# A change to a kernel

A Trainium2 kernel in Tile for eight cores. Each change is traced through the code before it is run; then its result is given, and at the end why.

## The inputs

From the reference program:

~~~python
kernel_name = 'mk_seq_postln_d1_jaxref_r4_1978d0'
~~~

The reference program's inputs, by name, type and shape, before any split over the cores:

~~~text
L0_attn_x: bfloat16 [4, 1024, 256]
L0_attn_Wq: bfloat16 [256, 256]
L0_attn_Wk: bfloat16 [256, 256]
L0_attn_Wv: bfloat16 [256, 256]
L0_attn_Wfc: bfloat16 [256, 256]
L0_ffn_router_weight: bfloat16 [32, 256]
L0_ffn_router_bias: bfloat16 [32]
L0_ffn_gate_w: bfloat16 [32, 128, 256]
L0_ffn_up_w: bfloat16 [32, 128, 256]
L0_ffn_down_w: bfloat16 [32, 256, 128]
L0_ffn_shared_gate_w: bfloat16 [256, 256]
L0_ffn_shared_up_w: bfloat16 [256, 256]
L0_ffn_shared_down_w: bfloat16 [256, 256]
~~~

## The kernel

This version passes the check below. Parts that the changes do not touch are left out, as marked.

~~~python
import concourse.bass as bass
from concourse import mybir
from concourse.masks import make_identity
BF = mybir.dt.bfloat16
F32 = mybir.dt.float32
F16 = mybir.dt.float16
I32 = mybir.dt.int32
AF = mybir.ActivationFunctionType
OP = mybir.AluOpType
AX = mybir.AxisListType
def input_shard_spec():
    return {"L0_attn_x": (("core_a", "core_b"), "hbm", None)}
def layernorm(nc, sm, h, out, mag, tag, nb=4):
    st = sm.tile([128, nb, 6], F32, name="st" + tag)
    mv = sm.tile([128, nb, 2], F32, name="mv" + tag)
    for j in range(nb):
        nc.vector.bn_stats(out=st[:, j, :], in_=h(j))
    for j in range(nb):
        nc.vector.bn_aggr(out=mv[:, j, :], in_=st[:, j, :])
    ve = sm.tile([128, nb], F32, name="ve" + tag)
    nc.vector.tensor_scalar(out=ve[:], in0=mv[:, :, 1], scalar1=1e-5, scalar2=None, op0=OP.add)
    rs = sm.tile([128, nb], F32, name="rs" + tag)
    nc.gpsimd.tensor_tensor(out=rs[:], in0=ve[:], in1=mag[:, 0:nb], op=OP.pow)
    nm = sm.tile([128, nb], F32, name="nm" + tag)
# ... lines 25 to 31 left out
def kernel(tc, ins, outs):
    nc = tc.nc
    out = outs[0]
    V, A, G, PE = nc.vector, nc.scalar, nc.gpsimd, nc.tensor
# ... lines 36 to 39 left out
    with tc.sbuf_pool(name="sb", bufs=1) as sb, tc.sbuf_pool(name="sm", bufs=1) as sm, \
            tc.tile_pool(name="dr", bufs=1, space=bass.MemoryType.DRAM) as dr, tc.sbuf_pool(name="wk", bufs=3) as wk:
        abp = tc.sbuf_pool(name="ab", bufs=1)
        ab = abp.__enter__()
        xp_ = ab.tile([128, 4, 256], BF, name="xp_")
        wq = ab.tile([128, 2, 256], BF, name="wq")
        wkk = ab.tile([128, 2, 256], BF, name="wkk")
        wv = ab.tile([128, 2, 256], BF, name="wv")
        rb1 = sm.tile([128, 32], BF, name="rb1")
        A.dma_start(out=xp_[:], in_=x.rearrange("(j p) c -> p j c", p=128))
        nc.sync.dma_start(out=wq[:], in_=ins["L0_attn_Wq"][:, :].rearrange("(b p) c -> p b c", p=128))
        A.dma_start(out=wkk[:], in_=ins["L0_attn_Wk"][:, :].rearrange("(b p) c -> p b c", p=128))
        nc.sync.dma_start(out=wv[:], in_=ins["L0_attn_Wv"][:, :].rearrange("(b p) c -> p b c", p=128))
        A.dma_start(out=rb1[:], in_=ins["L0_ffn_router_bias"][:].unsqueeze(0).to_broadcast([128, 32]))
        xT = sb.tile([128, 2, 512], BF, name="xT")
        WqkT = ab.tile([128, 2, 512], BF, name="WqkT")
        WvP = ab.tile([128, 2, 16, 2, 16], BF, name="WvP")
        WfT = ab.tile([128, 2, 256], BF, name="WfT")
        WrT = sb.tile([128, 2, 32], BF, name="WrT")
        sgT = sb.tile([128, 2, 256], BF, name="sgT")
        suT = sb.tile([128, 2, 256], BF, name="suT")
        sdT = sb.tile([128, 2, 256], BF, name="sdT")
        GT = sb.tile([128, 2, 4096], BF, name="GT")
        UT = sb.tile([128, 2, 4096], BF, name="UT")
        DT = sb.tile([128, 8192], BF, name="DT")
# ... lines 65 to 76 left out
        idb = sb.tile([128, 128], BF, name="idb")
        make_identity(nc, idb[:])
        pi = sm.tile([128, 1], I32, name="pi")
        G.iota(pi[:], pattern=[[0, 1]], base=0, channel_multiplier=1)
        WfP = ab.tile([128, 2, 16, 256], BF, name="WfP")
        G.memset(WfP[:].rearrange("p a b c -> p (a b c)").bitcast(F32), 0.0)
        wz = ab.tile([128, 512], BF, name="wz")
        V.memset(wz[:], 0.0)
        mag = sm.tile([128, 4], F32, name="mag")
        V.memset(mag[:], -0.5)
        dum = sm.tile([128, 4], F32, name="dum")
        A.activation(dum[:], mag[:], AF.Exp)
        idh = sb.tile([128, 128], F16, name="idh")
        V.tensor_copy(idh[:], idb[:])
        pb = sm.tile([128, 2], I32, name="pb")
        V.tensor_single_scalar(out=pb[:, 0:1], in_=pi[:], scalar=1, op=OP.bitwise_and)
        V.tensor_single_scalar(out=pb[:, 1:2], in_=pi[:], scalar=16, op=OP.bitwise_and)
        mo = sm.tile([128, 2], F32, name="mo")
        ms = sm.tile([128, 2], F32, name="ms")
        V.tensor_copy(mo[:, 1:2], pb[:, 0:1])
        rcol = sm.tile([128, 1], F32, name="rcol")
        pr = sm.tile([128, 1], I32, name="pr")
        V.tensor_single_scalar(out=pr[:], in_=pi[:], scalar=31, op=OP.bitwise_and)
        V.tensor_scalar(out=rcol[:], in0=pr[:], scalar1=1.0, scalar2=None, op0=OP.add)
        V.tensor_scalar(out=ms[:, 1:2], in0=pb[:, 1:2], scalar1=0.0625, scalar2=None, op0=OP.mult)
        V.tensor_scalar(out=mo[:, 0:1], in0=mo[:, 1:2], scalar1=-1.0, scalar2=1.0, op0=OP.mult, op1=OP.add)
        V.tensor_scalar(out=ms[:, 0:1], in0=ms[:, 1:2], scalar1=-1.0, scalar2=1.0, op0=OP.mult, op1=OP.add)
        wfd = dr.tile([256, 256], BF, name="wfd")
        G.dma_start(out=wfd[:, :].rearrange("(k p) o -> p k o", p=128), in_=WfT[:])
# ... lines 106 to 109 left out
        ng = sm.tile([128, 32], I32, name="ng")
        G.iota(ng[:], pattern=[[1, 32]], base=0, channel_multiplier=0)
        nidx = sm.tile([128, 32], F32, name="nidx")
        G.tensor_scalar(out=nidx[:], in0=ng[:], scalar1=-1e-30, scalar2=None, op0=OP.mult)
        io32 = sm.tile([32, 32], F32, name="io32")
        G.tensor_copy(io32[:], ng[0:32, :])
        ecol = sm.tile([32, 1], F16, name="ecol")
        G.tensor_copy(ecol[:], pi[0:32, :])
        tri = sm.tile([128, 128], F16, name="tri")
        G.memset(tri[:], 1.0)
        G.affine_select(out=tri[:], in_=tri[:], pattern=[[1, 128]], compare_op=OP.is_ge, fill=0.0, base=0,
                        channel_multiplier=-1)
        onm = sm.tile([128, 128], F16, name="onm")
        G.memset(onm[:], 1.0)
        s4 = sm.tile([32, 1], F32, name="s4")
        G.tensor_scalar(out=s4[:], in0=pi[0:32, :], scalar1=3.5, scalar2=None, op0=OP.is_lt)
        adc = sm.tile([32, 1], F32, name="adc")
        G.tensor_scalar(out=adc[:], in0=pi[0:32, :], scalar1=-1.0 / 64, scalar2=None, op0=OP.mult)
        s4m = sm.tile([32, 1], F32, name="s4m")
        G.tensor_scalar(out=s4m[:], in0=pi[0:32, :], scalar1=1.0, scalar2=-1000.0, op0=OP.add, op1=OP.mult)
        G.tensor_tensor(out=s4m[:], in0=s4m[:], in1=s4[:], op=OP.mult)
        G.tensor_tensor(out=adc[:], in0=adc[:], in1=s4m[:], op=OP.add)
        adr = sm.tile([32, 32], F32, name="adr")
        G.tensor_scalar(out=adr[:], in0=ng[0:32, :], scalar1=-1.0 / 64, scalar2=None, op0=OP.mult)
        for e in range(4):
            G.memset(adr[:, e:e + 1], -e / 64 - 1000.0 * (e + 1))
        ior = sm.tile([128, 32], F16, name="ior")
        G.tensor_scalar(out=ior[:], in0=ng[:], scalar1=1.0, scalar2=None, op0=OP.add)
        on1 = sm.tile([128, 1], F16, name="on1")
        G.memset(on1[:], 1.0)
        rb = sm.tile([128, 32], F32, name="rb")
        G.tensor_scalar(out=rb[:], in0=rb1[:], scalar1=0.5, scalar2=None, op0=OP.add)
        gs = sm.tile([128, 4, 8], F32, name="gs")
        G.memset(gs[:].rearrange("p j g -> p (j g)"), -1e30)
        x1h = sb.tile([128, 4, 256], F16, name="x1h")
        x1T = sb.tile([128, 2, 512], F16, name="x1T")
        with tc.psum_pool(name="pa", bufs=1) as pa:
            def bank(shape, dt, name, b):
                return pa.tile(shape, dt, tag=name, name=name, offset=2048 * b)
# ... lines 149 to 151 left out
            ET = mybir.EngineType
            with tc.manual_schedule(engines={ET.PE, ET.DVE, ET.Activation}):
# ... lines 154 to 175 left out
                QKp = ab.tile([128, 4, 2, 16, 2, 16], F16, name="QKp")
                QKT = ab.tile([128, 4, 2, 32, 16], F16, name="QKT")
                K2 = ab.tile([128, 4, 16, 16], F16, name="K2")
                VT = ab.tile([128, 64, 2, 16], F16, name="VT")
                V2 = ab.tile([128, 64, 32], F16, name="V2")
                P = ab.tile([128, 2, 4, 8, 16], F16, name="P")
                Pn = ab.tile([128, 2, 4, 8, 16], F16, name="Pn")
                PT = ab.tile([128, 2, 4, 4, 32], F16, name="PT")
                at = ab.tile([128, 16, 4, 4, 4], F16, name="at")
                xc = xT[:].rearrange("p k (b c n) -> p k c b n", c=4, n=16)
                S = [None, None]
                rz = [None, None]
                def evac(T):
                    for o in range(2):
                        dst = QKp[:, T, :, :, o, :].rearrange("p a h d -> p (a h) d")
                        src = qk[T][:].rearrange("p (n d) -> p n d", d=16)
                        if T == 0 and o == 1:
                            V.tensor_scalar(out=dst, in0=src, scalar1=mo[:, o:o + 1], scalar2=None, op0=OP.mult)
                        else:
                            A.activation(dst, src, AF.Copy, scale=mo[:, o:o + 1])
                def turn(T):
                    V.transpose(QKT[:, T].rearrange("p a i h -> p a h i"),
                                QKp[:, T].rearrange("p a h o d -> p a h (o d)"))
                def pairs(T):
                    kv = QKT[:, T:T + 2, 1].rearrange("p T (i o) h -> p T i o h", o=2)
                    V.tensor_tensor(out=K2[:, T:T + 2], in0=kv[:, :, :, 0], in1=kv[:, :, :, 1], op=OP.add)
                def scores(hf):
                    S[hf] = bank([128, 4, 512], F32, f"S{hf}", 4 * hf)
                    for Tl in range(2):
                        T = 2 * hf + Tl
# ... lines 206 to 216 left out
                def view(hf):
                    return S[hf][:, :, 0:128].rearrange("p j (q t) -> p j q t", t=16)
                def rowmax(hf):
                    m = wk.tile([128, 4, 8], F16, tag="m", name="m")
                    V.tensor_reduce(out=m[:], in_=view(hf), axis=AX.X, op=OP.max, negate=True)
                    for j in range(4):
                        PE.matmul(S[hf][:, j, 0:128], lhsT=idh[:], rhs=m[:, j].unsqueeze(2).to_broadcast([128, 8, 16]),
                                  start=False, stop=True, skip_group_check=True)
                def rowsum(hf):
                    z = wk.tile([128, 4, 8], F32, tag="z", name="z")
                    V.tensor_reduce(out=z[:], in_=P[:, hf], axis=AX.X, op=OP.add)
                    rz[hf] = wk.tile([128, 4, 8], F32, tag="rz", name="rz")
                    V.reciprocal(rz[hf][:], z[:])
                def norm(hf):
                    V.tensor_tensor(out=Pn[:, hf], in0=P[:, hf],
                                    in1=rz[hf][:].unsqueeze(3).to_broadcast([128, 4, 8, 16]), op=OP.mult)
                    V.transpose(PT[:, hf], Pn[:, hf].rearrange("p j (q s) t -> p j q (s t)", s=2))
                def turn_v(hf):
                    V.transpose(V2[:].rearrange("p (b T) n -> p b T n", T=4)[:, :, 2 * hf:2 * hf + 2],
                                VT[:].rearrange("p (b T) s t -> p b T (s t)", T=4)[:, :, 2 * hf:2 * hf + 2])
                def attend(hf):
                    O = bank([128, 4, 512], F32, f"O{hf}", 4 * hf)
                    for Tl in range(2):
                        T = 2 * hf + Tl
# ... lines 241 to 252 left out
                def keep(hf, O):
                    for Tl in range(2):
                        A.copy(at[:, :, :, :, 2 * hf + Tl].rearrange("p h c n -> p c n h"),
                               O[:, :, 64 * Tl:64 * Tl + 64].rearrange("p c (n h) -> p c n h", h=16))
# ... lines 257 to 265 left out
                for t in range(16):
                    for k in range(2):
                        for c in range(4):
                            PE.matmul(vv[t // 4][32 * c:32 * c + 32, t % 4, :],
                                      lhsT=WvP[:, k, t].rearrange("p o d -> p (o d)"), rhs=xc[:, k, c], start=(k == 0),
                                      stop=(k == 1), tile_position=(0, 32 * c), skip_group_check=True)
                    if t % 4 == 3:
                        src = vv[t // 4][:].rearrange("p t (j s n) -> p t j s n", s=2, n=16)
                        dst = VT[:].rearrange("p (j n) s t -> p t j s n", n=16)
                        for s2 in range(2):
                            A.activation(dst[:, t - 3:t + 1, :, s2], src[:, :, :, s2], AF.Copy,
                                         scale=ms[:, s2:s2 + 1])
                evac(2)
                scores(0)
                rowmax(0)
                A.activation(P[:, 0], view(0), AF.Exp, scale=0.25)
                evac(3)
                turn_v(0)
# ... lines 284 to 292 left out
                rowmax(1)
                A.activation(P[:, 1], view(1), AF.Exp, scale=0.25)
                A.activation(dum[:], P[:, 1, 0, 0, 0:4], AF.Silu)
                rowsum(1)
                norm(1)
                F = [bank([128, 256], F32, f"F{j}", j) for j in range(4)]
                for j in range(4):
                    for k in range(2):
                        PE.matmul(F[j][:, 128 * k:128 * k + 128], lhsT=xT[:, k, 128 * j:128 * j + 128], rhs=idb[:],
                                  start=(k == 0), stop=False, skip_group_check=True)
                O1 = attend(1)
                keep(1, O1)
                av = at[:].rearrange("p h c n T -> p h (c n T)")
                for h in range(16):
                    for s2 in range(2):
                        for j in range(4):
                            pj = slice(32 * j, 32 * j + 32)
                            PE.matmul(F[j][64 * s2:64 * s2 + 64, :], lhsT=av[pj, h, :], rhs=WfP[pj, s2, h, :],
                                      start=False, stop=(h == 15), tile_position=(32 * j, 64 * s2),
                                      skip_group_check=True)
                wn = bank([128, 512], F32, "wn", 5)
                for _ in range(14):
                    PE.matmul(wn[:], lhsT=xT[:, 0, 0:128], rhs=xT[:, 0, :], start=True, stop=True)
            layernorm(nc, sm, lambda j: F[j][:], x1h, mag, "a")
            abp.__exit__(None, None, None)
            mop = tc.sbuf_pool(name="mo", bufs=1, reuse_waits="tile")
            mo_ = mop.__enter__()
            NS, NF = 11, 3
            hdc = mo_.tile([128, 2, 4, 128], F16, name="hdc")
            G.memset(hdc[:].rearrange("p t s r -> p (t s r)").bitcast(F32), 0.0)
            GTv = GT[:].rearrange("p k (e i) -> p k e i", i=128)
            UTv = UT[:].rearrange("p k (e i) -> p k e i", i=128)
            DTv = DT[:].rearrange("p (e h) -> p e h", h=256)
            y = [bank([128, 2, 256], F32, f"y{h}", 4 + h) for h in range(2)]
            def gate_up(n, gl, ul):
                g = bank([128, 512], F32, f"g{n}", 2 + n % 2)
                u = bank([128, 512], F32, f"u{n}", 6 + n % 2)
                for k in range(2):
                    PE.matmul(g[:], lhsT=gl(k), rhs=x1T[:, k], start=(k == 0), stop=(k == 1))
                for k in range(2):
                    PE.matmul(u[:], lhsT=ul(k), rhs=x1T[:, k], start=(k == 0), stop=(k == 1))
                return g, u
            def static(n, gl, ul, name):
                g, u = gate_up(n, gl, ul)
                sl = wk.tile([128, 512], F16, tag="sl", name="sl")
                A.activation(sl[:], g[:], AF.Silu)
                uc = wk.tile([128, 512], F16, tag="uc", name="uc")
                A.copy(uc[:], u[:])
                hd = sm.tile([128, 512], F16, name=name)
                G.tensor_tensor(out=hd[:], in0=sl[:], in1=uc[:], op=OP.mult)
                return hd
            def shared(n):
                cs = slice(128 * n, 128 * n + 128)
                return static(n, lambda k: sgT[:, k, cs], lambda k: suT[:, k, cs], f"hs{n}")
            def first(n):
                return static(2 + n, lambda k: GTv[:, k, n, :], lambda k: UTv[:, k, n, :], f"hf{n}")
            def down(hw, rhs, halves=(0, 1), last=False):
                for h in halves:
                    for j in range(2):
                        c0 = 128 * (2 * h + j if len(halves) == 2 else j)
                        PE.matmul(y[h][:, j, :], lhsT=hw[:, c0:c0 + 128], rhs=rhs, start=False, stop=last,
                                  skip_group_check=True)
            def numbers(t, a, n):
                _, evs = nc.values_load_multi_w_load_instructions(
                    t[0:1, bass.ds(a, n)], engines=(ET.PE,), min_val=0, max_val=31,
                    skip_runtime_bounds_check_because="the list holds expert numbers")
                return [bass.ds(ev, 1) for ev in evs]
            def dense(n, e, d=""):
                g, u = gate_up(n, lambda k: GTv[:, k, e, :], lambda k: UTv[:, k, e, :])
                sl = wk.tile([128, 512], F16, tag="sl" + d, name="sl")
                A.activation(sl[:], g[:], AF.Silu)
                hd = wk.tile([128, 512], F16, tag="hd" + d, name="hd")
                V.tensor_tensor(out=hd[:], in0=sl[:], in1=u[:], op=OP.mult)
                return hd
            def weigh(hd, i, src, d=""):
                if src is None:
                    b = i % 2 if isinstance(i, int) else 0
                    wb = bank([128, 512], F32, f"wbd{i if isinstance(i, int) else 'i'}", b)
                    PE.matmul(wb[:], lhsT=ohm[:, bass.ds(i, 1)].to_broadcast([32, 128]), rhs=wT[:], start=True, stop=True)
                    src = wb[:]
                hw = wk.tile([128, 512], F16, tag="hw" + d, name="hw")
                V.tensor_tensor(out=hw[:], in0=hd[:], in1=src, op=OP.mult)
                return hw
            with tc.manual_schedule(engines={ET.PE, ET.DVE, ET.Activation}):
                xp = [bank([128, 512], F16, f"xp{k}", 6 + k) for k in range(2)]
                for k in range(2):
                    for j in range(4):
                        PE.transpose(xp[k][:, 128 * j:128 * j + 128], x1h[:, j, 128 * k:128 * k + 128], idh[:])
                V.tensor_copy(x1T[:, 0], xp[0][:])
                A.copy(x1T[:, 1], xp[1][:])
                L = bank([128, 4, 32], F32, "L", 0)
                for k in range(2):
                    for j in range(4):
                        PE.matmul(L[:, j, :], lhsT=x1T[:, k, 128 * j:128 * j + 128], rhs=WrT[:, k, :],
                                  start=(k == 0 and j == 0), stop=(k == 1), skip_group_check=True)
                th = sm.tile([128, 4, 32], F32, name="th")
                A.activation(th[:], L[:], AF.Tanh, scale=0.5)
                for h in range(2):
                    for j in range(2):
                        PE.matmul(y[h][:, j, :], lhsT=idh[:], rhs=x1h[:, 2 * h + j, :], start=(j == 0), stop=False,
                                  skip_group_check=True)
                hs = [shared(0), shared(1)]
                hf = [first(0), first(1)]
                down(hs[0], sdT[:, 0, :])
                sf = sm.tile([128, 4, 4, 8], F32, name="sf")
                sff = sf[:].rearrange("p j g e -> p j (g e)")
                V.scalar_tensor_tensor(out=sff, in0=th[:], scalar=0.5,
                                       in1=rb[:].unsqueeze(1).to_broadcast([128, 4, 32]), op0=OP.mult, op1=OP.add)
                g8 = sm.tile([128, 4, 4, 8], F32, name="g8")
                for j in range(4):
# ... lines 403 to 405 left out
                gt = sm.tile([128, 4, 8], F32, name="gt")
                for j in range(4):
                    V.max(out=gt[:, j, :], in_=gs[:, j, :])
                gm = sm.tile([128, 4, 4], F32, name="gm")
                V.tensor_tensor(out=gm[:], in0=gs[:, :, 0:4], in1=gt[:, :, 1:2].to_broadcast([128, 4, 4]), op=OP.is_ge)
                tm = sm.tile([128, 4, 4, 8], F32, name="tm")
                tmf = tm[:].rearrange("p j g e -> p j (g e)")
                V.tensor_tensor(out=tm[:], in0=sf[:], in1=gm[:].unsqueeze(3).to_broadcast([128, 4, 4, 8]), op=OP.mult)
                V.tensor_tensor(out=tmf, in0=tmf, in1=nidx[:].unsqueeze(1).to_broadcast([128, 4, 32]), op=OP.add)
                m8 = sm.tile([128, 4, 8], F32, name="m8")
                for j in range(4):
                    V.max(out=m8[:, j, :], in_=tmf[:, j, :])
                sel = sm.tile([128, 4, 32], F16, name="sel")
                V.tensor_tensor(out=sel[:], in0=tmf, in1=m8[:, :, 3:4].to_broadcast([128, 4, 32]), op=OP.is_ge)
                cl = bank([32, 128], F32, "cl", 1)
                for j in range(4):
# ... lines 422 to 426 left out
                sg = sm.tile([128, 4, 32], F32, name="sg")
                G.tensor_scalar(out=sg[:], in0=th[:], scalar1=0.5, scalar2=0.5, op0=OP.mult, op1=OP.add)
                w = sm.tile([128, 4, 32], F32, name="w")
                V.tensor_tensor(out=w[:], in0=sel[:], in1=sg[:], op=OP.mult)
                hf.append(first(2))
                krow = sm.tile([32, 32], F32, name="krow")
                V.tensor_tensor(out=krow[:], in0=cl[:, 0:32], in1=adr[:], op=OP.add)
                kcol = sm.tile([32, 1], F32, name="kcol")
                V.tensor_tensor(out=kcol[:], in0=cl[:, 32:33], in1=adc[:], op=OP.add)
                ws = sm.tile([128, 4], F32, name="ws")
                V.tensor_reduce(out=ws[:], in_=w[:], axis=AX.X, op=OP.add)
                pos = sm.tile([32, 1], F32, name="pos")
                jk = sm.tile([32, 3, 32], F32, name="jk")
# ... lines 440 to 442 left out
                ohp = sm.tile([32, 32], F16, name="ohp")
# ... lines 444 to 446 left out
                lst = sm.tile([1, 32], I32, name="lst")
                V.tensor_copy(lst[:], cl[0:1, 64:96])
                w16 = sm.tile([128, 4, 32], F16, name="w16")
# ... lines 450 to 458 left out
                wT = sb.tile([32, 512], F16, name="wT")
                A.copy(wT[:], wp[:])
                nd = sm.tile([32, 1], F32, name="nd")
                V.tensor_scalar(out=jk[:, 1], in0=krow[:], scalar1=32.4, scalar2=None, op0=OP.is_gt, op1=OP.add,
                                accum_out=nd[:])
                nn = sm.tile([32, 1], F32, name="nn")
                V.tensor_scalar(out=jk[:, 2], in0=krow[:], scalar1=0.4, scalar2=None, op0=OP.is_gt, op1=OP.add,
                                accum_out=nn[:])
                act = sm.tile([32, 1], F32, name="act")
                V.tensor_scalar(out=act[:], in0=kcol[:], scalar1=0.4, scalar2=None, op0=OP.is_gt)
                dd = sm.tile([32, 1], F32, name="dd")
                V.scalar_tensor_tensor(out=dd[:], in0=nn[:], scalar=-8.0, in1=nd[:], op0=OP.add, op1=OP.max)
                isd = sm.tile([32, 1], F32, name="isd")
                V.scalar_tensor_tensor(out=isd[:], in0=pos[:], scalar=dd[:, 0:1], in1=s4[:], op0=OP.is_lt, op1=OP.max)
                posc = sm.tile([32, 1], F32, name="posc")
                V.tensor_tensor(out=posc[:], in0=pos[:], in1=dd[:], op=OP.subtract)
                ohm = sm.tile([32, 32], F16, name="ohm")
                V.tensor_scalar(out=ohm[:], in0=io32[:], scalar1=pos[:, 0:1], scalar2=isd[:, 0:1], op0=OP.is_equal,
                                op1=OP.mult)
                rs = sm.tile([128, 4, 32], F16, name="rs")
                V.tensor_tensor(out=rs[:], in0=rk[:], in1=sel[:], op=OP.mult)
                ohc = sm.tile([32, 8], F16, name="ohc")
                V.tensor_scalar(out=ohc[:], in0=io32[:, 0:8], scalar1=posc[:, 0:1], scalar2=act[:, 0:1], op0=OP.is_equal,
                                op1=OP.mult)
                di = sm.tile([1, 1], I32, name="di")
                V.tensor_copy(di[:], dd[0:1, :])
                ohr = sm.tile([32, 8, 32], F16, name="ohr")
                G.tensor_copy(ohr[:], ohc[:].unsqueeze(2).to_broadcast([32, 8, 32]))
                hf3 = gate_up(5, lambda k: GTv[:, k, 3, :], lambda k: UTv[:, k, 3, :])
                sl3 = wk.tile([128, 512], F16, tag="sl", name="sl")
                A.activation(sl3[:], hf3[0][:], AF.Silu)
                wl = bank([32, 512], F32, "wl", 1)
                PE.matmul(wl[:], lhsT=ohm[:], rhs=wT[:], start=True, stop=True)
                wls = sb.tile([32, 512], F16, name="wls")
                A.copy(wls[:], wl[:])
                wld = dr.tile([32, 512], F16, name="wld")
                nc.sync.dma_start(out=wld[:, :], in_=wls[:])
                wbs = mo_.tile([128, NS + 4, 512], F16, name="wbs")
                for a, b, t in ((0, 2, 0), (2, 4, 2), (4, 6, 4), (28, 30, NS), (30, 32, NS + 2), (6, NS, 6)):
                    nc.sync.dma_start(out=wbs[:, t:t + b - a, :],
                                      in_=wld[a:b, :].unsqueeze(0).to_broadcast([128, b - a, 512]))
                rp = bank([32, 512], F16, "rp", 0)
                for j in range(4):
                    PE.transpose(rp[:, 128 * j:128 * j + 128], rs[:, j, :], idh[:])
                rT = sm.tile([32, 512], F16, name="rT")
                A.copy(rT[:], rp[:])
                uc3 = wk.tile([128, 512], F16, tag="uc", name="uc")
                A.copy(uc3[:], hf3[1][:])
                hf.append(sm.tile([128, 512], F16, name="hf3"))
                G.tensor_tensor(out=hf[3][:], in0=sl3[:], in1=uc3[:], op=OP.mult)
                ev = numbers(lst, 0, NS)
                D, hw, fw = [None] * NS, [None] * NS, [None] * 4
                WS = [mo_.tile([128, 512], F16, name=f"WS{t}") for t in range(2)]
                lh = [ohr[:, 4 * t:4 * t + 4].rearrange("p s r -> p (s r)") for t in range(2)]
                wbf = [mo_.tile([128, 512], F16, name=f"wbf{t}") for t in range(2)]
                def dense_gu(i):
                    D[i] = list(gate_up(6 + i, lambda k: GTv[:, k, ev[i], :], lambda k: UTv[:, k, ev[i], :]))
                    sl = wk.tile([128, 512], F16, tag="sl", name="sl")
                    A.activation(sl[:], D[i][0][:], AF.Silu)
                    D[i].append(sl)
                def dense_hd(i):
                    hd = mo_.tile([128, 512], F16, name=f"hd{i}")
                    V.tensor_tensor(out=hd[:], in0=D[i][2][:], in1=D[i][1][:], op=OP.mult)
                    D[i] = hd
                def dense_hw(i):
                    hw[i] = mo_.tile([128, 512], F16, name=f"hw{i}")
                    V.tensor_tensor(out=hw[i][:], in0=D[i][:], in1=wbs[:, i, :], op=OP.mult)
                def dense_down(i):
                    down(hw[i], DTv[:, ev[i], :])
                def weigh_static(n, eng):
                    fw[n] = sm.tile([128, 512], F16, name=f"fw{n}")
                    eng.tensor_tensor(out=fw[n][:], in0=hf[n][:], in1=wbs[:, NS + n, :], op=OP.mult)
                def map_weights(t):
                    wbc = bank([128, 512], F32, f"wbc{t}", 1)
                    PE.matmul(wbc[:], lhsT=lh[t], rhs=wT[:], start=True, stop=True)
                    A.copy(wbf[t][:], wbc[:])
                def map_ranks(t):
                    rbc = bank([128, 512], F32, f"rbc{t}", 1)
                    PE.matmul(rbc[:], lhsT=lh[t], rhs=rT[:], start=True, stop=True)
                    V.scalar_tensor_tensor(out=WS[t][:], in0=rbc[:], scalar=rcol[:, 0:1], in1=wbf[t][:],
                                           op0=OP.is_equal, op1=OP.mult)
                dense_gu(0)
                lc = bank([128, 64], F32, "lc", 0)
                PE.matmul(lc[0:1, 32:40], lhsT=ecol[:], rhs=ohc[:], start=True, stop=True, skip_group_check=True)
                for j in range(4):
                    PE.matmul(lc[:, 8 * j:8 * j + 8], lhsT=rT[:, 128 * j:128 * j + 128], rhs=ohc[:], start=(j == 0),
                              stop=True, skip_group_check=True)
                lsc = sm.tile([1, 8], I32, name="lsc")
                V.tensor_copy(lsc[:], lc[0:1, 32:40])
                Gc = mo_.tile([128, 4, 8, 32], F16, name="Gc")
                V.tensor_tensor(out=Gc[:].rearrange("p j s r -> p (j s) r"),
                                in0=lc[:, 0:32].unsqueeze(2).to_broadcast([128, 32, 32]),
                                in1=ior[:].unsqueeze(1).to_broadcast([128, 32, 32]), op=OP.is_equal)
                map_weights(0)
                dense_hd(0)
                dense_gu(1)
                dense_hd(1)
                xg = bank([128, 2, 256], F32, "xg", 0)
                for k in range(2):
                    for j in range(4):
                        PE.matmul(xg[:, k, :], lhsT=x1h[:, j, 128 * k:128 * k + 128],
                                  rhs=Gc[:, j].rearrange("p s r -> p (s r)"), start=(j == 0), stop=(j == 3),
                                  skip_group_check=True)
                xgT = mo_.tile([128, 2, 256], F16, name="xgT")
                A.copy(xgT[:], xg[:])
                down(hs[1], sdT[:, 1, :])
                dense_gu(2)
                dense_hd(2)
                map_weights(1)
                ec = numbers(lsc, 0, 8)
                dense_hw(0)
                gu = bank([128, 2, 256], F32, "gu", 0)
                def segments(a, b):
                    for s in range(a, b):
                        for z, W in enumerate((GTv, UTv)):
                            for k in range(2):
                                PE.matmul(gu[:, z, 32 * s:32 * s + 32], lhsT=W[:, k, ec[s], :],
                                          rhs=xgT[:, k, 32 * s:32 * s + 32], start=(k == 0), stop=(k == 1),
                                          skip_group_check=True)
                segments(0, 4)
                dense_down(0)
                segments(4, 8)
                dense_hw(1)
                slc = mo_.tile([128, 256], F16, name="slc")
                A.activation(slc[:], gu[:, 0, :], AF.Silu)
                for t in range(2):
                    for s in range(4):
                        c = slice(128 * t + 32 * s, 128 * t + 32 * s + 32)
                        V.tensor_tensor(out=hdc[:, t, s, 32 * s:32 * s + 32], in0=slc[:, c], in1=gu[:, 1, c], op=OP.mult)
                dense_hw(2)
                map_ranks(0)
                dense_down(1)
                map_ranks(1)
                for n in range(4):
                    weigh_static(n, V if n % 2 else G)
                dense_down(2)
                eo = bank([128, 2, 256], F32, "eo", 1)
                for t in range(2):
                    for s in range(4):
                        PE.matmul(eo[:, t, :], lhsT=hdc[:, t, s, :], rhs=DTv[:, ec[4 * t + s], :], start=(s == 0),
                                  stop=(s == 3), skip_group_check=True)
                eoh = mo_.tile([128, 2, 256], F16, name="eoh")
                A.copy(eoh[:], eo[:])
            def fill(h, last=False):
                for n in range(4):
                    down(fw[n][:, 256 * h:256 * h + 256], DTv[:, n, :], halves=(h,))
                for t in range(2):
                    down(WS[t][:, 256 * h:256 * h + 256], eoh[:, t, :], halves=(h,))
            tc.no_sync_barrier()
            cnt = nc.values_load(di[0:1, 0:1], min_val=0, max_val=28)
            with tc.If(cnt > NS):
                es = numbers(lst, NS, 2)
                hd = [dense(NS + 1 + z, es[z], "a") for z in range(2)]
                for z in range(2):
                    down(weigh(hd[z], NS + z, None, "a"), DTv[:, es[z], :])
            with tc.If(cnt > NS + 2):
                with tc.For_i(NS + 2, cnt, 1) as i:
                    e, = numbers(lst, i, 1)
                    down(weigh(dense(0, e, "b"), i, None, "b"), DTv[:, e, :])
            of = out[:, :, :].rearrange("a b c -> (a b) c").rearrange("(r j p) c -> j p r c", p=128, j=4)
            pieces = [(0, 2), (2, 1), (3, 1)]
            ob = [mo_.tile([128, n, 256], BF, name=f"ob{j}") for j, n in pieces]
            every = [mo_.tile([128, 8, n * 256], BF, name=f"every{j}") for j, n in pieces]
            st = sm.tile([128, 4, 6], F32, name="stb")
            mv = sm.tile([128, 4, 2], F32, name="mvb")
            ve = sm.tile([128, 4], F32, name="veb")
            rv = sm.tile([128, 4], F32, name="rvb")
            nm = sm.tile([128, 4], F32, name="nmb")
            def moments(j0, n):
                for j in range(j0, j0 + n):
                    V.bn_stats(out=st[:, j, :], in_=y[j // 2][:, j % 2, :])
                for j in range(j0, j0 + n):
                    V.bn_aggr(out=mv[:, j, :], in_=st[:, j, :])
                V.tensor_scalar(out=ve[:, j0:j0 + n], in0=mv[:, j0:j0 + n, 1], scalar1=1e-5, scalar2=None, op0=OP.add)
                G.tensor_tensor(out=rv[:, j0:j0 + n], in0=ve[:, j0:j0 + n], in1=mag[:, 0:n], op=OP.pow)
            with tc.collective(replica_groups=[list(range(8))], shared_outs=[e[:] for e in every], sems=3) as cc, \
                    tc.manual_schedule(engines={ET.PE, ET.DVE, ET.Activation}):
                def send(i):
                    j0, n = pieces[i]
                    cc.remote_dma_broadcast_einops(every[i][:], ob[i][:].rearrange("p j c -> p (j c)"),
                                                   remote_sem=cc.sems[i], repeat="R p f -> S p R f")
                    cc.wait_inc(cc.sems[i], 16, acquire=[every[i][:]])
                    ew = every[i][:].rearrange("p r (j c) -> p j r c", j=n)
                    for j in range(n):
                        eng = nc.scalar if j0 + j == 3 else nc.sync
                        eng.dma_start(out=of[j0 + j], in_=ew[:, j])
                def pair_down(p, js=(0, 1)):
                    h, i, hw_ = p
                    for j in js:
                        for z in range(2):
                            PE.matmul(y[h][:, j, :], lhsT=hw_[:, z, 128 * j:128 * j + 128], rhs=DTv[:, ev[i + z], :],
                                      start=False, stop=True, skip_group_check=True)
                prev = None
                NP = (NS - NF) // 2
                for h in range(2):
                    hs_ = slice(256 * h, 256 * h + 256)
                    for q in range(NP):
                        i = NF + 2 * q
                        g = bank([128, 2, 256], F32, f"gh{h}{q}", 2 + q % 2)
                        u = bank([128, 2, 256], F32, f"uh{h}{q}", 6 + q % 2)
                        for dst, W in ((g, GTv), (u, UTv)):
                            for z in range(2):
                                for k in range(2):
                                    PE.matmul(dst[:, z, :], lhsT=W[:, k, ev[i + z], :], rhs=x1T[:, k, hs_],
                                              start=(k == 0), stop=(k == 1), skip_group_check=True)
                        sl = wk.tile([128, 2, 256], F16, tag="sl", name="sl")
                        A.activation(sl[:], g[:], AF.Silu)
                        hd = wk.tile([128, 2, 256], F16, tag="hd", name="hd")
                        V.tensor_tensor(out=hd[:], in0=sl[:], in1=u[:], op=OP.mult)
                        hw_ = wk.tile([128, 2, 256], F16, tag="hw", name="hw")
                        V.tensor_tensor(out=hw_[:], in0=hd[:], in1=wbs[:, i:i + 2, hs_], op=OP.mult)
                        if q == (0 if h == 0 else NP - 1):
                            fill(h)
                        if prev is not None:
                            pair_down(prev)
                        prev = h, i, hw_
                        if h == 1 and q == 0:
                            moments(0, 2)
                        if h == 1 and q == 1:
                            V.scalar_tensor_tensor(out=nm[:, 0:2], in0=mv[:, 0:2, 0], scalar=-1.0, in1=rv[:, 0:2],
                                                   op0=OP.mult, op1=OP.mult)
                            for j in range(2):
                                A.activation(ob[0][:, j, :], y[0][:, j, :], AF.Identity, bias=nm[:, j:j + 1],
                                             scale=rv[:, j:j + 1])
                            send(0)
                for j in range(2):
                    pair_down(prev, (j,))
                    moments(2 + j, 1)
                for j in range(2):
                    V.tensor_scalar(out=ob[1 + j][:, 0, :], in0=y[1][:, j, :], scalar1=mv[:, 2 + j, 0:1],
                                    scalar2=rv[:, 2 + j:3 + j], op0=OP.subtract, op1=OP.mult)
                    send(1 + j)
        mop.__exit__(None, None, None)
~~~

## The check

Each version is built for the chip and then run in the instruction-level simulator with its race detector on. The run must end, and the outputs must be finite and agree with the reference within bounds. A version can fail by a data race, a semaphore race, a deadlock, NaN or inf, wrong values, a read of memory that it has not written, or a refusal by the build. The simulator fills memory that was never written with NaN and refuses most reads of bytes that still belong to an earlier tile. Tile gives a tile its slot at its first write; tiles of one tag take their slots in the order in which the code first writes them, while other ready work may be reordered; a deadlock over slots is found when the kernel is built.

## Change 1, to the kernel above

~~~diff
--- before.py
+++ after.py
@@ -318,8 +318,8 @@
             mop = tc.sbuf_pool(name="mo", bufs=1, reuse_waits="tile")
             mo_ = mop.__enter__()
             NS, NF = 11, 3
-            hdc = mo_.tile([128, 2, 4, 128], F16, name="hdc")
-            G.memset(hdc[:].rearrange("p t s r -> p (t s r)").bitcast(F32), 0.0)
+            hdc = mo_.tile([128, 2, 640], F16, name="hdc")
+            G.memset(hdc[:].rearrange("p t s -> p (t s)").bitcast(F32), 0.0)
             GTv = GT[:].rearrange("p k (e i) -> p k e i", i=128)
             UTv = UT[:].rearrange("p k (e i) -> p k e i", i=128)
             DTv = DT[:].rearrange("p (e h) -> p e h", h=256)
@@ -538,72 +538,7 @@
                     V.scalar_tensor_tensor(out=WS[t][:], in0=rbc[:], scalar=rcol[:, 0:1], in1=wbf[t][:],
                                            op0=OP.is_equal, op1=OP.mult)
                 dense_gu(0)
-                lc = bank([128, 64], F32, "lc", 0)
-                PE.matmul(lc[0:1, 32:40], lhsT=ecol[:], rhs=ohc[:], start=True, stop=True, skip_group_check=True)
-                for j in range(4):
-                    PE.matmul(lc[:, 8 * j:8 * j + 8], lhsT=rT[:, 128 * j:128 * j + 128], rhs=ohc[:], start=(j == 0),
-                              stop=True, skip_group_check=True)
-                lsc = sm.tile([1, 8], I32, name="lsc")
-                V.tensor_copy(lsc[:], lc[0:1, 32:40])
-                Gc = mo_.tile([128, 4, 8, 32], F16, name="Gc")
-                V.tensor_tensor(out=Gc[:].rearrange("p j s r -> p (j s) r"),
-                                in0=lc[:, 0:32].unsqueeze(2).to_broadcast([128, 32, 32]),
-                                in1=ior[:].unsqueeze(1).to_broadcast([128, 32, 32]), op=OP.is_equal)
-                map_weights(0)
-                dense_hd(0)
                 dense_gu(1)
-                dense_hd(1)
-                xg = bank([128, 2, 256], F32, "xg", 0)
-                for k in range(2):
-                    for j in range(4):
-                        PE.matmul(xg[:, k, :], lhsT=x1h[:, j, 128 * k:128 * k + 128],
-                                  rhs=Gc[:, j].rearrange("p s r -> p (s r)"), start=(j == 0), stop=(j == 3),
-                                  skip_group_check=True)
-                xgT = mo_.tile([128, 2, 256], F16, name="xgT")
-                A.copy(xgT[:], xg[:])
-                down(hs[1], sdT[:, 1, :])
-                dense_gu(2)
-                dense_hd(2)
-                map_weights(1)
-                ec = numbers(lsc, 0, 8)
-                dense_hw(0)
-                gu = bank([128, 2, 256], F32, "gu", 0)
-                def segments(a, b):
-                    for s in range(a, b):
-                        for z, W in enumerate((GTv, UTv)):
-                            for k in range(2):
-                                PE.matmul(gu[:, z, 32 * s:32 * s + 32], lhsT=W[:, k, ec[s], :],
-                                          rhs=xgT[:, k, 32 * s:32 * s + 32], start=(k == 0), stop=(k == 1),
-                                          skip_group_check=True)
-                segments(0, 4)
-                dense_down(0)
-                segments(4, 8)
-                dense_hw(1)
-                slc = mo_.tile([128, 256], F16, name="slc")
-                A.activation(slc[:], gu[:, 0, :], AF.Silu)
-                for t in range(2):
-                    for s in range(4):
-                        c = slice(128 * t + 32 * s, 128 * t + 32 * s + 32)
-                        V.tensor_tensor(out=hdc[:, t, s, 32 * s:32 * s + 32], in0=slc[:, c], in1=gu[:, 1, c], op=OP.mult)
-                dense_hw(2)
-                map_ranks(0)
-                dense_down(1)
-                map_ranks(1)
-                for n in range(4):
-                    weigh_static(n, V if n % 2 else G)
-                dense_down(2)
-                eo = bank([128, 2, 256], F32, "eo", 1)
-                for t in range(2):
-                    for s in range(4):
-                        PE.matmul(eo[:, t, :], lhsT=hdc[:, t, s, :], rhs=DTv[:, ec[4 * t + s], :], start=(s == 0),
-                                  stop=(s == 3), skip_group_check=True)
-                eoh = mo_.tile([128, 2, 256], F16, name="eoh")
-                A.copy(eoh[:], eo[:])
-            def fill(h, last=False):
-                for n in range(4):
-                    down(fw[n][:, 256 * h:256 * h + 256], DTv[:, n, :], halves=(h,))
-                for t in range(2):
-                    down(WS[t][:, 256 * h:256 * h + 256], eoh[:, t, :], halves=(h,))
             tc.no_sync_barrier()
             cnt = nc.values_load(di[0:1, 0:1], min_val=0, max_val=28)
             with tc.If(cnt > NS):
@@ -631,6 +566,11 @@
                     V.bn_aggr(out=mv[:, j, :], in_=st[:, j, :])
                 V.tensor_scalar(out=ve[:, j0:j0 + n], in0=mv[:, j0:j0 + n, 1], scalar1=1e-5, scalar2=None, op0=OP.add)
                 G.tensor_tensor(out=rv[:, j0:j0 + n], in0=ve[:, j0:j0 + n], in1=mag[:, 0:n], op=OP.pow)
+            def fill(h, ns, ts):
+                for n in ns:
+                    down(fw[n][:, 256 * h:256 * h + 256], DTv[:, n, :], halves=(h,))
+                for t in ts:
+                    down(WS[t][:, 256 * h:256 * h + 256], eoh[:, t, :], halves=(h,))
             with tc.collective(replica_groups=[list(range(8))], shared_outs=[e[:] for e in every], sems=3) as cc, \
                     tc.manual_schedule(engines={ET.PE, ET.DVE, ET.Activation}):
                 def send(i):
@@ -642,47 +582,124 @@
                     for j in range(n):
                         eng = nc.scalar if j0 + j == 3 else nc.sync
                         eng.dma_start(out=of[j0 + j], in_=ew[:, j])
-                def pair_down(p, js=(0, 1)):
-                    h, i, hw_ = p
+                NP = (NS - NF) // 2
+                pu, ph = {}, {}
+                def pair_gu(h, q):
+                    i, hs_ = NF + 2 * q, slice(256 * h, 256 * h + 256)
+                    g = bank([128, 2, 256], F32, f"gh{h}{q}", 2 + (q + 1) % 2)
+                    u = bank([128, 2, 256], F32, f"uh{h}{q}", 6 + (q + 1) % 2)
+                    for dst, W in ((g, GTv), (u, UTv)):
+                        for z in range(2):
+                            for k in range(2):
+                                PE.matmul(dst[:, z, :], lhsT=W[:, k, ev[i + z], :], rhs=x1T[:, k, hs_],
+                                          start=(k == 0), stop=(k == 1), skip_group_check=True)
+                    sl = wk.tile([128, 2, 256], F16, tag="sl", name="sl")
+                    A.activation(sl[:], g[:], AF.Silu)
+                    pu[h, q] = u, sl
+                def pair_hw(h, q):
+                    i, hs_ = NF + 2 * q, slice(256 * h, 256 * h + 256)
+                    u, sl = pu[h, q]
+                    hd = wk.tile([128, 2, 256], F16, tag="hd", name="hd")
+                    V.tensor_tensor(out=hd[:], in0=sl[:], in1=u[:], op=OP.mult)
+                    ph[h, q] = wk.tile([128, 2, 256], F16, tag="hw", name="hw")
+                    V.tensor_tensor(out=ph[h, q][:], in0=hd[:], in1=wbs[:, i:i + 2, hs_], op=OP.mult)
+                def pair_down(h, q, js=(0, 1)):
                     for j in js:
                         for z in range(2):
-                            PE.matmul(y[h][:, j, :], lhsT=hw_[:, z, 128 * j:128 * j + 128], rhs=DTv[:, ev[i + z], :],
-                                      start=False, stop=True, skip_group_check=True)
-                prev = None
-                NP = (NS - NF) // 2
-                for h in range(2):
-                    hs_ = slice(256 * h, 256 * h + 256)
-                    for q in range(NP):
-                        i = NF + 2 * q
-                        g = bank([128, 2, 256], F32, f"gh{h}{q}", 2 + q % 2)
-                        u = bank([128, 2, 256], F32, f"uh{h}{q}", 6 + q % 2)
-                        for dst, W in ((g, GTv), (u, UTv)):
-                            for z in range(2):
-                                for k in range(2):
-                                    PE.matmul(dst[:, z, :], lhsT=W[:, k, ev[i + z], :], rhs=x1T[:, k, hs_],
-                                              start=(k == 0), stop=(k == 1), skip_group_check=True)
-                        sl = wk.tile([128, 2, 256], F16, tag="sl", name="sl")
-                        A.activation(sl[:], g[:], AF.Silu)
-                        hd = wk.tile([128, 2, 256], F16, tag="hd", name="hd")
-                        V.tensor_tensor(out=hd[:], in0=sl[:], in1=u[:], op=OP.mult)
-                        hw_ = wk.tile([128, 2, 256], F16, tag="hw", name="hw")
-                        V.tensor_tensor(out=hw_[:], in0=hd[:], in1=wbs[:, i:i + 2, hs_], op=OP.mult)
-                        if q == (0 if h == 0 else NP - 1):
-                            fill(h)
-                        if prev is not None:
-                            pair_down(prev)
-                        prev = h, i, hw_
-                        if h == 1 and q == 0:
-                            moments(0, 2)
-                        if h == 1 and q == 1:
-                            V.scalar_tensor_tensor(out=nm[:, 0:2], in0=mv[:, 0:2, 0], scalar=-1.0, in1=rv[:, 0:2],
-                                                   op0=OP.mult, op1=OP.mult)
-                            for j in range(2):
-                                A.activation(ob[0][:, j, :], y[0][:, j, :], AF.Identity, bias=nm[:, j:j + 1],
-                                             scale=rv[:, j:j + 1])
-                            send(0)
+                            PE.matmul(y[h][:, j, :], lhsT=ph[h, q][:, z, 128 * j:128 * j + 128],
+                                      rhs=DTv[:, ev[NF + 2 * q + z], :], start=False, stop=True, skip_group_check=True)
+                lc = bank([128, 64], F32, "lc", 0)
+                PE.matmul(lc[0:1, 32:40], lhsT=ecol[:], rhs=ohc[:], start=True, stop=True, skip_group_check=True)
+                for j in range(4):
+                    PE.matmul(lc[:, 8 * j:8 * j + 8], lhsT=rT[:, 128 * j:128 * j + 128], rhs=ohc[:], start=(j == 0),
+                              stop=True, skip_group_check=True)
+                lsc = sm.tile([1, 8], I32, name="lsc")
+                V.tensor_copy(lsc[:], lc[0:1, 32:40])
+                Gc = mo_.tile([128, 4, 8, 32], F16, name="Gc")
+                V.tensor_tensor(out=Gc[:].rearrange("p j s r -> p (j s) r"),
+                                in0=lc[:, 0:32].unsqueeze(2).to_broadcast([128, 32, 32]),
+                                in1=ior[:].unsqueeze(1).to_broadcast([128, 32, 32]), op=OP.is_equal)
+                dense_hd(0)
+                dense_hd(1)
+                map_weights(0)
+                dense_gu(2)
+                dense_hd(2)
+                dense_hw(0)
+                dense_hw(1)
+                xg = bank([128, 2, 256], F32, "xg", 0)
+                for k in range(2):
+                    for j in range(4):
+                        PE.matmul(xg[:, k, :], lhsT=x1h[:, j, 128 * k:128 * k + 128],
+                                  rhs=Gc[:, j].rearrange("p s r -> p (s r)"), start=(j == 0), stop=(j == 3),
+                                  skip_group_check=True)
+                xgT = mo_.tile([128, 2, 256], F16, name="xgT")
+                A.copy(xgT[:], xg[:])
+                down(hs[1], sdT[:, 1, :])
+                map_weights(1)
+                ec = numbers(lsc, 0, 8)
+                pair_gu(0, 0)
+                gu = bank([128, 2, 256], F32, "gu", 0)
+                def segments(a, b):
+                    for s in range(a, b):
+                        for z, W in enumerate((GTv, UTv)):
+                            for k in range(2):
+                                PE.matmul(gu[:, z, 32 * s:32 * s + 32], lhsT=W[:, k, ec[s], :],
+                                          rhs=xgT[:, k, 32 * s:32 * s + 32], start=(k == 0), stop=(k == 1),
+                                          skip_group_check=True)
+                segments(0, 4)
+                dense_down(0)
+                segments(4, 8)
+                slc = mo_.tile([128, 2, 4, 32], F16, name="slc")
+                guv = gu[:].rearrange("p z (t s r) -> p z t s r", t=2, s=4)
+                A.activation(slc[:], guv[:, 0], AF.Silu)
+                dense_hw(2)
+                pair_hw(0, 0)
+                dense_down(1)
+                pair_gu(0, 1)
+                map_ranks(0)
+                V.tensor_tensor(out=hdc[:].rearrange("p t (s q) -> p t s q", q=160)[:, :, :, 0:32], in0=slc[:],
+                                in1=guv[:, 1], op=OP.mult)
+                pair_hw(0, 1)
+                dense_down(2)
+                map_ranks(1)
+                for n in range(4):
+                    weigh_static(n, V if n % 2 else G)
+                pair_down(0, 0)
+                pair_gu(0, 2)
+                pair_hw(0, 2)
+                eo = bank([128, 2, 256], F32, "eo", 1)
+                for t in range(2):
+                    for s in range(4):
+                        PE.matmul(eo[:, t, :], lhsT=hdc[:, t, 128 * s:128 * s + 128], rhs=DTv[:, ec[4 * t + s], :],
+                                  start=(s == 0), stop=(s == 3), skip_group_check=True)
+                eoh = mo_.tile([128, 2, 256], F16, name="eoh")
+                A.copy(eoh[:], eo[:])
+                pair_down(0, 1)
+                pair_gu(0, 3)
+                pair_hw(0, 3)
+                pair_down(0, 2)
+                fill(0, range(4), range(2))
+                pair_gu(1, 0)
+                pair_hw(1, 0)
+                pair_down(0, 3)
+                moments(0, 2)
+                pair_gu(1, 1)
+                pair_hw(1, 1)
+                pair_down(1, 0)
+                V.scalar_tensor_tensor(out=nm[:, 0:2], in0=mv[:, 0:2, 0], scalar=-1.0, in1=rv[:, 0:2], op0=OP.mult,
+                                       op1=OP.mult)
                 for j in range(2):
-                    pair_down(prev, (j,))
+                    A.activation(ob[0][:, j, :], y[0][:, j, :], AF.Identity, bias=nm[:, j:j + 1], scale=rv[:, j:j + 1])
+                send(0)
+                pair_gu(1, 2)
+                pair_hw(1, 2)
+                pair_down(1, 1)
+                pair_gu(1, 3)
+                pair_hw(1, 3)
+                pair_down(1, 2)
+                fill(1, range(4), range(2))
+                for j in range(2):
+                    pair_down(1, 3, (j,))
                     moments(2 + j, 1)
                 for j in range(2):
                     V.tensor_scalar(out=ob[1 + j][:, 0, :], in0=y[1][:, j, :], scalar1=mv[:, 2 + j, 0:1],
~~~

### Trace

1. The diff, hunk by hunk.
 - Hunk 1: `hdc` goes from `[128, 2, 4, 128]` to `[128, 2, 640]` F16, and the memset view follows.
 - Hunk 2: from the first manual block it removes everything after `dense_gu(0)` except `dense_gu(1)`, along with the old `fill`. The block now ends with `dense_gu(0)`, `dense_gu(1)`. `tc.no_sync_barrier()` and the two `tc.If` blocks follow.
 - Hunk 3: a new `fill(h, ns, ts)` before the collective.
 - Hunk 4: the pair loop becomes `pair_gu`, `pair_hw` and `pair_down`. The removed work (`lc`, `Gc`, `dense_hd`, `xg`, `gu`, `eo`) moves inside the collective, after both `If`s. Banks: 0 for `lc/xg/gu`, 1 for `wbc/rbc/eo`, 2/3 and 6/7 for the gate and up tiles. Tags `sl`, `hd`, `hw`, 3 slots each.

2. `hdc` layout. The write view is `"p t (s q) -> p t s q", q=160` with `[:, :, :, 0:32]`, so segment s lands at 160s to 160s+31: 0, 160, 320, 480. The read is `hdc[:, t, 128 * s:128 * s + 128]`. For s=0 it covers 0-127 and holds the segment at 0. For s=1 it covers 128-255 with the segment at local 32. For s=3 it covers 384-511 with the segment 480-511 at local 96. Each slice holds only its own segment, at local column 32s as before. The memset covers 1280 F16, which is 640 F32. Correct.

3. The merged multiply takes `in0=slc[:]` as `[128,2,4,32]` from SBUF and `in1=guv[:, 1]` of the same shape from PSUM, with output in SBUF. It has one PSUM tensor input, which the Trainium skill's PSUM page permits to VectorE. `A.activation(slc[:], guv[:, 0], ...)` has equal shapes too. Legal.

4. What is alive when the first block ends? `dense_gu(0)` calls `gate_up(6 + 0)`: `g6` at bank `2 + 6 % 2` = 2, `u6` at bank `6 + 6 % 2` = 6. `dense_gu(1)` calls `gate_up(7)`: `g7` at bank 3, `u7` at bank 7. Each Silu reads g into `sl`, so g6 and g7 have had their last read. The up tiles have not: `D[i] = list(gate_up(...))` keeps u, and its reader is `V.tensor_tensor(out=hd[:], in0=D[i][2][:], in1=D[i][1][:], op=OP.mult)` in `dense_hd(i)`. In the old order `dense_hd(0)`, `(1)` and `(2)` all came before the barrier. In the new order `dense_hd(0)` and `dense_hd(1)` are traced inside the collective, after both `If`s.

5. Does anything between touch banks 6 and 7? The first `If` runs `dense(NS + 1 + z, es[z], "a")` for z = 0, 1.
 - z=0: n = 12, so `gate_up(12)` places `g12` at bank 2 and `u12` at bank `6 + 12 % 2` = 6.
 - z=1: n = 13, so `g13` is at bank 3 and `u13` at bank 7.
 - The second `If` runs `dense(0, e, "b")`, with `g0` at bank 2 and `u0` at bank 6.
 So `u12` and `u0` need the bytes of `u6`, and `u13` needs those of `u7`.

6. Can `u12` have its place? `bank` passes `offset=2048 * b`, so it cannot move to another bank. A tile takes its place at its first write, here the first matmul of `ul(k)` into `u12`. `u6` is released only after all its accessors, and `dense_hd(0)` is one of them. That instruction stands after the `If`; the contents of an `If` are scheduled as a unit and cannot be mixed with outside instructions, so `dense_hd(0)` cannot be pulled in front. The write of `u12` waits for the release of `u6`, the release waits for `dense_hd(0)`, and `dense_hd(0)` is behind the `If` that holds the write. That is a cycle over slots.

7. Does the value of `cnt` matter? The body is traced and scheduled whether or not the branch is taken at run time, so the cycle exists at build. Were the place handed over anyway, `dense_hd(0)` would read bytes that now belong to `u12` or `u0`, a different failure but still one. `sl` is not part of it: the branches use tags `sla` and `slb`, and bank 0/1 tiles `wbd11`, `wbd12`, `wbdi` follow `rp` and `wl`, whose readers come before the barrier.

8. Remaining banks after the `If`s. `dense_gu(2)` is `gate_up(8)`: banks 2 and 6, after `dense_hd(0)`. `pair_gu(0,0)` takes 2 + 1 = 3 and 7, after `dense_hd(1)`. `pair_gu(0,1)` takes 2 and 6, after `dense_hd(2)`. `pair_gu(0,2)` takes 3 and 7, after `pair_hw(0,0)`; `pair_gu(1,3)` takes 2 and 6, after `pair_hw(1,1)`. Each u has been read before its bank is reused, so this part is sound.

9. Banks 0 and 1. `lc` is read by `lsc` and `Gc` before `xg`; `xg` is copied to `xgT` before `gu`. Bank 1 runs `wbc0`, `wbc1`, `rbc0`, `rbc1`, `eo`, each read before the next is written. The `start` matmuls of `gu` clear bits for the bank, but each 32-column group has finished before the next starts. Closed.

10. Tag `hw`: `ph[0,3]` is the fourth tile and needs the slot of `ph[0,0]`, whose last reader `pair_down(0, 0)` is traced earlier. `ph[1,0]` needs `ph[0,1]`, read by `pair_down(0, 1)` earlier; `ph[1,3]` needs `ph[1,0]`, read by `pair_down(1, 0)` earlier. Tag `sl`: `sl3`, D0 and D1 fill three; D2 needs `sl3` freed by the GpSimd multiply into `hf[3]`, earlier. No cycle here.

11. Names and sums. `fill` runs after `weigh_static`, `map_ranks` and the `eoh` copy. `y[0]` gets `hs[1]`, `dense_down(0..2)`, the four pairs and `fill(0)` before `moments(0, 2)`; `y[1]` likewise ends with `pair_down(1, 3, ...)` before its moments. The arithmetic is complete. `hdc` grows by 512 bytes a partition, which is small.

12. Weighing: the arithmetic, the new layout and the pair pipeline hold. The one fault is that `u6` and `u7` stay live across conditional blocks that claim banks 6 and 7 at fixed offsets. It does not depend on the data or the schedule. The forecast is a slot deadlock found at build.

Verdict before the run: it deadlocks (chance of passing: 8 in 100).

### Result

The version deadlocked.

~~~text
concourse.bass_interp.DeadlockException: Deadlock detected!
Tile u12_1481 (needed by I-1474, BassTileConditionalBlock from kernel.py::544) is waiting for a slot of tag 'u12' (without tag= or offset=, a tile's tag is its name) of pool 'pa' (bufs=1); live tiles on the bytes of that tag's free slots: u6_1443.
If tiles on the same bytes must be live at the same time, give one of them other bytes, for example with offset= or a larger ring window.
Core 0, ins I-1516, BassTileConditionalBlock from kernel.py::549 deadlocked waiting for instruction I-1509, InstMatmult from kernel.py::371 to start in instruction I-1516
Core 0, ins I-1516, BassTileConditionalBlock from kernel.py::549 deadlocked waiting for instruction I-1514, InstMatmult from kernel.py::353 to start in instruction I-1516
Core 0, ins I-1516, BassTileConditionalBlock from kernel.py::549 deadlocked waiting for instruction I-1484, InstMatmult from kernel.py::333 to start in instruction I-1516
Core 0, ins I-1516, BassTileConditionalBlock from kernel.py::549 deadlocked waiting for instruction I-1513, InstMatmult from kernel.py::353 to start in instruction I-1516
Core 0, ins I-1516, BassTileConditionalBlock from kernel.py::549 deadlocked waiting for instruction I-1482, InstMatmult from kernel.py::331 to start in instruction I-1516
Core 0, ins I-1567, InstMatmult from kernel.py::612 deadlocked waiting for instruction I-1509, InstMatmult from kernel.py::371 to start in instruction I-1567
Core 0, ins I-1567, InstMatmult from kernel.py::612 deadlocked waiting for instruction I-1543, InstMatmult from kernel.py::371 to start in instruction I-1567
Core 0, ins I-1568, InstMatmult from kernels/tile_own_80403f
~~~

## Trying a fix

Steps 4 to 6 found this fault: `u12_1481`, needed by conditional block I-1474, waits on live `u6_1443`, whose reader `dense_hd(0)` follows that block. `u7` holds `u13` the same way. Both readers must precede the barrier. The message is cut at its end.

~~~diff
--- before.py
+++ after.py
@@ -540,4 +540,6 @@
                 dense_gu(0)
                 dense_gu(1)
+                dense_hd(0)
+                dense_hd(1)
             tc.no_sync_barrier()
             cnt = nc.values_load(di[0:1, 0:1], min_val=0, max_val=28)
@@ -620,6 +622,4 @@
                                 in0=lc[:, 0:32].unsqueeze(2).to_broadcast([128, 32, 32]),
                                 in1=ior[:].unsqueeze(1).to_broadcast([128, 32, 32]), op=OP.is_equal)
-                dense_hd(0)
-                dense_hd(1)
                 map_weights(0)
                 dense_gu(2)
~~~

Both multiplies now read `u6` and `u7` before the conditional blocks, so banks 6 and 7 are free for `u12`, `u13` and `u0`. Their results live in the named SBUF tiles `hd0` and `hd1`, which no branch claims. No tile is added and the later rotations of `sl`, `hd` and `hw` keep their order. The main remaining risk is a fault hidden by this build failure, such as in loading `ec` inside the collective. Chance of passing: 85 in 100.

The patched version passed the check.

The pass confirms that with both reads before the conditional blocks the slot cycle is gone and no second fault was behind it; it was not run on a chip. "Both readers must precede the barrier" is too strong: `dense_gu(1)` could instead follow the `If`s, together with `dense_hd(1)`. The patch cures the fault and gives up only the deferral of two multiplies. The second multiply was not tested alone.

## Why change 1 failed

A fixed-offset tile that is written before an `If` and whose last read is held behind it keeps its bytes through the whole block, so no arm may write another tile on those bytes. The rule comes from the message and from the language's scheduling of an `If` as one unit. In the original kernel `dense_hd(0)`, `(1)` and `(2)` all stood before the barrier.

On a chip. The build stops while the instructions are being ordered, so no program exists and nothing reaches a chip.

The trace in hindsight. The forecast of a slot deadlock was right, and steps 4 to 6 decided it.

Step 1 miscalls the block that ends with `dense_gu(1)` the first manual block; it is the second of the kernel's three `tc.manual_schedule` blocks, and nothing in the forecast rests on that. The reason in step 6 is incomplete, though its conclusion holds: the unit rule keeps `dense_hd(0)` out of the arms, but what puts it behind them is its place in the later `tc.manual_schedule` block behind the `lsc` copy and `Gc`, which read `lc`; the message shows the first matmul into `lc` (line 612) waiting for the arms' matmuls of line 371.

The second collision in step 5, `u13` against `u7`, is not in the part of the message printed; the patched version removes it as well. The failing build did not test steps 8 to 11. The patched version keeps the layout and the pair pipeline that steps 2, 3 and 8 to 11 judge sound, apart from the place of the two multiplies, and its pass agrees with them.

To carry over. When work is moved across a `tc.If` in Tile, list each fixed-offset PSUM tile written before it and read after it, and compare its bank with every bank that the arms write.
